# A change to a kernel

A Trainium2 kernel in raw Bass. Each change is traced through the code before it is run; then its result is given, and at the end why.

## The inputs

From the reference program:

~~~python
kernel_name = 'mk_prb_d1_jaxref_r4_92c536'
~~~

The reference program's inputs, by name, type and shape:

~~~text
L0_attn_x: float32 [4, 1024, 256]
L0_attn_W_qkv: float32 [256, 768]
L0_attn_b_qkv: float32 [768]
L0_attn_W_out: float32 [256, 256]
L0_attn_b_out: float32 [256]
L0_ffn_w_gate: float32 [16, 256]
L0_ffn_w1_e: float32 [16, 128, 256]
L0_ffn_w3_e: float32 [16, 128, 256]
L0_ffn_w2_e: float32 [16, 256, 128]
L0_ffn_w1_s: float32 [256, 256]
L0_ffn_w3_s: float32 [256, 256]
L0_ffn_w2_s: float32 [256, 256]
~~~

## The kernel

This version passes the check below. Parts that the changes do not touch are left out, as marked.

~~~python
from contextlib import ExitStack
import numpy as np
import concourse.bass as bass
from concourse import mybir
F32 = mybir.dt.float32
BF16 = mybir.dt.bfloat16
F32R = mybir.dt.float32r
I32, U32 = mybir.dt.int32, mybir.dt.uint32
ALU = mybir.AluOpType
ACT = mybir.ActivationFunctionType
AX = mybir.AxisListType
P = 128
B, T, C = 4, 1024, 256
N = B * T
H, D = 16, 16
NT = N // P
TPB = T // P
CC = C // P
E, F = 16, 128
NS = 2
G, TOPG, TOPK = 4, 2, 4
NX = N * TOPK // P + E
# ... lines 23 to 25 left out
HG = 4
NG = B * H // HG
GR = HG * D
QH = T // 2
VW = D + 1
# ... lines 31 to 34 left out
KR = TERMS * D
MR = PARTS
LANE = 64
SCALE = D ** -0.5
def need(eng, sem, n):
    if isinstance(n, int) and n <= 0:
        return
    eng.wait_ge(sem, n)
# ... lines 43 to 46 left out
    def __init__(self, eng, sem, passed=None):
        self.eng, self.sem, self.passed, self.base, self.n = eng, sem, passed, 0, 0
    def link(self, ins):
        self.n += 1
        ins.then_inc(self.sem, 1)
        self.follow(self.passed)
# ... lines 53 to 65 left out
def steps(eng, n, per, total, work):
    deepest = max(lag for lag, _ in work)
    def round_(j, count=per):
        for s in range(count):
            for lag, part in work:
                k = j * per + s - lag
                if isinstance(k, int) and not 0 <= k < total:
                    continue
                part(k, (s - lag) % per, j + (s - lag) // per)
    round_(0)
# ... lines 76 to 82 stand in the diff
        ps = lambda n, s: ctx.enter_context(nc.psum_tensor(n, s, F32))
        sem = lambda n: ctx.enter_context(nc.semaphore(n))
# ... lines 85 to 90 stand in the diff
        brest = sb("brest", [1, W])
        bparts = [sb(f"bpart{n}", [1, W], BF16) for n in range(3)]
# ... lines 93 to 95 left out
        ident = keep["ident"]
# ... lines 97 to 99 left out
        std = sb("std", [P, NT])
# ... lines 101 to 107 stand in the diff
        qr = sb("qr", [P, 2, 2 * C])
# ... lines 109 to 115 left out
        pT = [ps(f"pT{i}", [P, 512]) for i in range(2)]
        pQ = [ps(f"pQ{i}", [P, 512]) for i in range(2)]
        pV = [ps(f"pV{i}", [P, 512]) for i in range(2)]
        pR = [ps(f"pR{i}", [P, 512]) for i in range(2)]
        x_in = [sem(f"x_in{b}") for b in range(B)]
# ... lines 121 to 123 left out
        dve_own, pool_own = sem("dve_own_a"), sem("pool_own_a")
        var_ok, std_ok, root_ok = sem("var_ok"), sem("std_ok"), sem("root_ok")
        xn_ok, xT_ok, xt_ok = sem("xn_ok"), sem("xT_ok"), sem("xt_ok")
        qk_ok, qks_ok, vg_ok, vs_ok = sem("qk_ok"), sem("qks_ok"), sem("vg_ok"), sem("vs_ok")
        rc_ok, rs_ok, qr_ok, qrT_ok = sem("rc_ok"), sem("rs_ok"), sem("qr_ok"), sem("qrT_ok")
# ... lines 129 to 134 stand in the diff
        block = ctx.enter_context(nc.Block())
        x_tiles = x.rearrange("b (n p) c -> b p n c", p=P)
        TURN, PROJ, ROT, BACK = 2, 3, 4, 6
        @block.sync
        def _(sp):
# ... lines 140 to 145 left out
            sp.dma_start(ropesb[:], rope.rearrange("(n p) a d -> p n a d", p=P)).then_inc(c_in, 16)
            for b in range(1, B):
                sp.dma_start(xs[:, b * TPB:(b + 1) * TPB, :], x_tiles[b]).then_inc(x_in[b], 16)
# ... lines 149 to 154 stand in the diff
            def first_loads(k, t, b):
# ... lines 156 to 161 left out
            def store_parts(k, t, b):
                if t % 4 == 3 and k < NT - TPB:
                    sp.wait_ge(p1_ok, k + 1)
# ... lines 165 to 171 stand in the diff
        def _(pool):
# ... lines 173 to 283 left out
        def _(act):
# ... lines 285 to 296 left out
            def normalise(k, t, b):
                if t == 0:
                    act.wait_ge(root_ok, 1 if isinstance(k, int) and k == 0 else 2)
                need(act, xT_ok, k - 3)
                need(act, xn_out[t % 4], (b * TPB // 4 + t // 4) * 16)
                pick = lambda a: a.rearrange("p a b -> p (a b)")
                nc.scalar.activation(xn[:, t % 4, :], pick(xs[:, bass.ds(k, 1), :]), ACT.Identity,
# ... lines 304 to 311 stand in the diff
                need(act, qr_ok, k - 1)
                nc.scalar.activation(qks[:, t % 2, :], pQ[t % 2][:, :], ACT.Copy).then_inc(qks_ok, 1)
                act.wait_ge(vg_ok, k + 1)
# ... lines 315 to 335 left out
        def _(pe):
# ... lines 337 to 340 left out
            def turn(k, t, b):
                pe.wait_ge(xn_ok, k + 1)
                need(pe, xt_ok, k - 1)
                for c in range(CC):
                    mm = pe.transpose(pT[t % 2][:, c * P:(c + 1) * P], xn[:, t % 4, c * P:(c + 1) * P], ident[:])
                mm.then_inc(xT_ok, 1)
            def project(k, t, b):
                pe.wait_ge(xt_ok, k + 1)
# ... lines 349 to 361 stand in the diff
                pe.wait_ge(qr_ok, k + 1)
# ... lines 363 to 369 left out
    for part in range(PARTS):
# ... lines 371 to 386 left out
    rows = bass.ds(b * TPB, TPB)
# ... lines 388 to 445 left out
        own.link(v.tensor_reduce(keep["wk"][:, rows, :], gb["mw"][:], AX.X, ALU.add))
def running_count(v, own, gb, name):
    for sh, src, dst in ((1, name, "c"), (2, "c", "ex2"), (4, "ex2", "c"), (8, "c", "ms")):
        to = gb[dst][:] if dst == "ms" else gb[dst][:, :, PAD:]
        own.link(v.tensor_tensor(to, gb[src][:, :, PAD:], gb[src][:, :, PAD - sh:PAD - sh + E], ALU.add))
QUADS = 16
# ... lines 452 to 454 left out
SWITCH = (32 - AHEAD) // 2
ROWS1, ROWS0 = SWITCH, SWITCH + 8
# ... lines 457 to 460 left out
    half, pair, qi, par = task // 16, task % 16 // 8, task % 8 // 2, task % 2
    return half, par, pair, qi
def column(task):
    half, par, pair, qi = place_of(task)
# ... lines 465 to 483 left out
        dst = plan["s0" if n % 2 == 0 else "s1"]
# ... lines 485 to 499 left out
    for sh, src, dst in ((1, "nt", "c0"), (2, "c0", "c1"), (4, "c1", "c0"), (8, "c0", "c1")):
# ... lines 501 to 510 left out
    for sh, src, dst in ((1, "pad", "d0"), (2, "d0", "d1"), (4, "d1", "d0"), (8, "d0", "d1")):
# ... lines 512 to 547 left out
    for src, dst, runs, done in ((s_k, kt, K_RUNS, done), (s_q[0], qt[:, 0, :, :], Q_RUNS, done),
                                 (s_q[1], qt[:, 1, :, :], Q_RUNS, late)):
# ... lines 550 to 562 left out
def stage_b(nc, s_q, s_k, s_v, s_o, s_xn, s_xg, w13, w2, w_out, b_out, keep, first):
    with ExitStack() as ctx:
        sb = lambda n, s, d=F32: ctx.enter_context(nc.sbuf_tensor(n, s, d))
        sem = lambda n: ctx.enter_context(nc.semaphore(n))
        qt = [first["qt"], sb("qt1", [P, 2, HG // 2, QH], F32R)]
        kt = first["kt"]
        vt = [first["vt"], sb("vt1", [P, KC, HG * VW])]
        pr = sb("pr", [P, 8, QH])
# ... lines 571 to 579 stand in the diff
        po = ctx.enter_context(nc.psum_tensor("po", [P, 512], F32))
        qk_in = [first["qk_in"], sem("qk_in1")]
        late_in = [first["late_in"], sem("late_in1")]
        v_in = [first["v_in"], sem("v_in1")]
        pre_ok, keep_ok, tot_ok = sem("pre_ok"), sem("keep_ok"), sem("tot_ok")
        st_ok, exp_ok, pv_ok = sem("st_ok"), sem("exp_ok"), sem("pv_ok")
# ... lines 586 to 592 stand in the diff
            ("s0", [P, NT, E], F32), ("s1", [P, NT, E], F32), ("itile", [P, 2], I32), ("ijt", [P, E], I32), ("jt", [P, E], F32), ("pad", [P, E], F32),
# ... lines 594 to 604 left out
        row_in = [sem(f"row_in{i}") for i in range(2)]
# ... lines 606 to 612 stand in the diff
        before = [sum(len(uses(i)) for i in range(k)) for k in range(QUADS + 1)]
        PER = before[QUADS]
        def place(g, k, i):
            return FIRST + g * PER + before[k] + i
        @block.sync
        def _(sp):
            def load(buf, gi):
                load_operands(sp, s_q, s_k, qt[buf], kt[buf], gi, qk_in[buf], late_in[buf])
            def load_v(buf, j, gg):
                load_values(sp, s_v, vt[buf], j, gg, v_in[buf])
            def rows(use, half, buf):
                sp.wait_ge(mx_free, use + 1)
                for par in range(2):
# ... lines 626 to 636 stand in the diff
            rows(FIRST_ROWS, 0, 0)
            store_half(sp, s_q, s_k, first["stg"], B - 1, 1, first["st_out"][1])
            for i in range(2):
# ... lines 640 to 645 stand in the diff
                    if not (isinstance(g, int) and g == 0):
                        sp.wait_ge(st_ok, g * 64)
                        load(1 - gg, (g + 1) % NG)
# ... lines 649 to 661 stand in the diff
                if g == 0:
                    for i in range(2):
                        sp.wait_ge(first["st_out"][i], STORES * 16 * B)
# ... lines 665 to 674 left out
            rounds(sp, NG // 2, body)
            for i in range(2):
# ... lines 677 to 683 stand in the diff
        def _(pool):
            own = Chain(pool, pool_own, passed)
# ... lines 686 to 701 left out
                nc.gpsimd.tensor_copy(plan["slot"][:, sl, :], keep["where"][:, bass.ds(n * TOPK, TOPK)])\
                    .then_inc(slot_ok, 1)
                nc.gpsimd.tensor_copy(plan["rows"][:, sl, :, C:RW], plan["tok"][:, bass.ds(n, 1), :].rearrange("p a k -> p k a"))\
                    .then_inc(slot_ok, 1)
                wait_alone(pool, row_in[sl], 16 * (uses + 1), passed)
                nc.gpsimd.tensor_copy(plan["rows"][:, sl, 1:TOPK, 0:C],
                                      plan["rows"][:, sl, 0:1, 0:C].to_broadcast([P, TOPK - 1, C])).then_inc(slot_ok, 1)
# ... lines 709 to 719 left out
                    planned.link(nc.gpsimd.tensor_copy(plan["rows"][:, :, :, C], ids))
# ... lines 721 to 757 left out
        def _(act):
            def body(j):
                for gg in range(2):
                    g = j * 2 + gg
                    for k in range(QUADS):
                        q = g * QUADS + k
                        need(act, pv_ok, 2 * (q - 1))
                        for i in range(4):
                            act.wait_ge(st_ok, q * 4 + i + 1)
                            nc.scalar.activation(pr[:, (k % 2) * 4 + ORDER[i], :], pst[bank(gg, k, i)][:, :], ACT.Exp,
                                                 scale=SCALE).then_inc(exp_ok, 1)
# ... lines 769 to 785 stand in the diff
                half, col = task // 16, column(task)
                dve.wait_ge(mx_full, use + 1)
                nc.vector.tensor_reduce(mx[:, half, col:col + 1], pm[slot][:, :, :].rearrange("p a n -> p (a n)"),
                                        AX.X, ALU.max).then_inc(mx_free, 1)
            def maxrows(use, slot, half, sent):
# ... lines 791 to 804 stand in the diff
                if use == FIRST_ROWS - 3:
# ... lines 806 to 811 left out
            def body(j):
                for gg in range(2):
                    g = j * 2 + gg
                    for k in range(QUADS):
# ... lines 816 to 819 left out
# ... lines 820 to 840 stand in the diff
# ... lines 841 to 851 left out
            def turn_rows(slot, use, half, n):
                need(pe, mx_free, use - 1)
# ... lines 854 to 865 stand in the diff
                par, pair = h // 2, h % 2
                rows = slice(par * LANE, par * LANE + KR + MR)
# ... lines 868 to 893 left out
            def body(j):
                for gg in range(2):
                    g = j * 2 + gg
                    for k in range(QUADS):
# ... lines 898 to 905 left out
                        for m in range(2):
# ... lines 907 to 911 left out
                            if k == 1 and m == 0:
                                pe.wait_ge(v_in[gg], 16 * (j + 1))
                            if not (isinstance(q, int) and q == 0):
# ... lines 915 to 947 stand in the diff
        sem = lambda n: ctx.enter_context(nc.semaphore(n))
        w13, w2, eid = keep["w13"], keep["w2"], keep["eid"]
        slot, xg, ys = keep["slot"], keep["xg"], keep["ys"]
        xt = sb("xt_c", [P, 2, CC, P])
# ... lines 952 to 957 stand in the diff
        slot_ok = sem("c_slot_ok")
        g_in, y_out, o_out = keep["g_in"], keep["y_out"], keep["o_out"]
        xT_ok, xt_ok, gu_ok, sg_ok, hb_ok, hT_ok, ht_ok, yy_ok, ys_ok = (
            sem("c_" + n) for n in ("xT_ok", "xt_ok", "gu_ok", "sg_ok", "hb_ok", "hT_ok", "ht_ok", "yy_ok", "ys_ok"))
# ... lines 962 to 980 stand in the diff
                wait_alone(pool, g_in[t], 16 * (j + 1), passed)
                if not isinstance(j, int):
                    wait_alone(pool, y_out[t % 4], 16 * (2 * j + t // 4 - 1), passed)
                nc.gpsimd.tensor_copy(slot[:, t:t + 1], xg[:, t, C:RW]).then_inc(slot_ok, 1)
            def store(k, t, j):
                wait_alone(pool, slot_ok, k + 1, passed)
                wait_alone(pool, ys_ok, k + 1, passed)
                pool.indirect_dma_start(
                    out=s_y, out_offset=bass.IndirectOffsetOnAxis(ap=slot[:, t:t + 1], axis=0),
                    in_=ys[:, t % 4, :], in_offset=None).then_inc(y_out[t % 4], 16)
# ... lines 991 to 993 left out
            def turned(k, t, j):
                act.wait_ge(xT_ok, k + 1)
                need(act, gu_ok, k - 1)
                nc.scalar.activation(xt[:, t % 2, :, :], pT[t % 2][:, 0:C].rearrange("p (c n) -> p c n", c=CC),
                                     ACT.Copy).then_inc(xt_ok, 1)
            def silu(k, t, j):
                act.wait_ge(gu_ok, k + 1)
                need(act, hb_ok, k - 1)
                nc.scalar.activation(sg[:, t % 2, :], pG[t % 2][:, 0:F], ACT.Silu).then_inc(sg_ok, 1)
            steps(act, NX // PER, PER, NX, [(0, turned), (UP, silu)])
        @block.vector
        def _(dve):
            def output(k, t, j):
                dve.wait_ge(yy_ok, k + 1)
                need(dve, y_out[t % 4], (2 * j + t // 4) * 16)
                nc.vector.tensor_copy(ys[:, t % 4, :], pY[t % 2][:, 0:C]).then_inc(ys_ok, 1)
            def turned(k, t, j):
                dve.wait_ge(hT_ok, k + 1)
                need(dve, yy_ok, k - 1)
                nc.vector.tensor_copy(ht[:, t % 2, :], pH[t % 2][:, 0:P]).then_inc(ht_ok, 1)
            def gated(k, t, j):
                dve.wait_ge(sg_ok, k + 1)
# ... lines 1016 to 1022 stand in the diff
# ... lines 1023 to 1029 left out
            def turn(k, t, j):
                pe.wait_ge(g_in[t], 16 * (j + 1))
                need(pe, xt_ok, k - 1)
                for c in range(CC):
                    mm = pe.transpose(pT[t % 2][:, c * P:(c + 1) * P], xg[:, t, c * P:(c + 1) * P], ident[:])
                mm.then_inc(xT_ok, 1)
            def up(k, t, j):
                pe.wait_ge(xt_ok, k + 1)
                need(pe, hb_ok, k - 1)
                for c in range(CC):
                    mm = pe.matmul(pG[t % 2][:, 0:2 * F], xt[:, t % 2, c, :],
                                   w13[:, c, chosen(t), :].rearrange("p a n -> p (a n)"),
                                   start=(c == 0), stop=(c == CC - 1))
                mm.then_inc(gu_ok, 1)
            def turn_h(k, t, j):
                pe.wait_ge(hb_ok, k + 1)
                need(pe, ht_ok, k - 1)
                pe.transpose(pH[t % 2][:, 0:P], hb[:, t % 2, :], ident[:]).then_inc(hT_ok, 1)
            def down(k, t, j):
                pe.wait_ge(ht_ok, k + 1)
                need(pe, ys_ok, k - 1)
                pe.matmul(pY[t % 2][:, 0:C], ht[:, t % 2, :],
# ... lines 1052 to 1192 stand in the diff
        sb = lambda n, shape, d=F32: ctx.enter_context(nc.sbuf_tensor(n, shape, d))
        keep = dict(
            sel=sb("sel", [P, NT, E], BF16),
            mk=sb("mk", [P, NT, TOPK, E]),
            wk=sb("wk", [P, NT, TOPK]),
            pre=sb("pre", [P, NT, E]),
            tiles=sb("tiles", [P, NT, E]), tot=sb("tot", [P, E]),
            ones=sb("ones", [P, P], BF16), below=sb("below", [P, P], BF16),
# ... lines 1201 to 1207 stand in the diff
            vt=sb("vt0", [P, KC, HG * VW]),
# ... lines 1209 to 1227 stand in the diff
    cos, sin = np.cos(angle), np.sin(angle)
# ... lines 1229 to 1234 left out
    up = lambda e, s: np.concatenate([np.asarray(e), np.asarray(s).reshape(NS, F, C)], 0).transpose(2, 0, 1)
# ... lines 1236 to 1252 left out
~~~

## The check

Each version is built for the chip and then run in the instruction-level simulator with its race detector on. The run must end, and the outputs must be finite and agree with the reference within bounds. A version can fail by a data race, a semaphore race, a deadlock, NaN or inf, wrong values, a read of memory that it has not written, or a refusal by the build. The simulator fills memory that was never written with NaN and refuses most reads of bytes that still belong to an earlier tile.

## Change 1, to the kernel above

~~~diff
--- before.py
+++ after.py
@@ -76,7 +76,14 @@
     with eng.Fori(1, n) as j:
         round_(j)
     round_(n, deepest)
-def stage_a(nc, x, w_qkvg, b_qkv, rope, s_q, s_k, s_v, s_xn, keep, first):
+def straight(total, per, work):
+    deepest = max(lag for lag, _ in work)
+    for n in range(total + deepest):
+        for lag, part in work:
+            k = n - lag
+            if 0 <= k < total:
+                part(k, k % per, k // per)
+def stage_a(nc, x, w_qkvg, b_qkv, rope, s_q, s_k, s_v, s_xn, s_xt, keep, first):
     W = 3 * C + E
     with ExitStack() as ctx:
         sb = lambda n, s, d=F32: ctx.enter_context(nc.sbuf_tensor(n, s, d))
@@ -85,6 +92,7 @@
         stg = sb("stg", [P, 2, PARTS, 4, 4 * P], F32R)
         vst = sb("vst", [P, 2, H, VW])
         xn = sb("xn_a", [P, 4, C])
+        xt = sb("xt_a", [P, 4, CC, P])
         xs = sb("xs", [P, NT, C])
         wsb = sb("wsb", [P, CC, W])
         brow = sb("brow", [1, W])
@@ -101,7 +109,6 @@
         rstd = sb("rstd", [P, NT])
         nwt = sb("nwt", [P, NT])
         shift = sb("shift", [P, NT])
-        xt = sb("xt_a", [P, 2, CC, P])
         qks = sb("qks", [P, 2, 2 * C])
         rc = sb("rc", [P, 2, 2 * C])
         rs = sb("rs", [P, 2, 2 * C])
@@ -129,6 +136,7 @@
         p1_ok, p2_ok = sem("p1_ok"), sem("p2_ok")
         first["stg"] = stg
         st_out, v_out, xn_out = first["st_out"], first["v_out"], first["xn_out"]
+        xt_out = first["xt_out"]
         lg_ok, ex_ok, ex_used = sem("lg_ok"), sem("ex_ok"), sem("ex_used")
         sel_ok, mats_ok = sem("sel_ok"), sem("mats_ok")
         passed, passed_dve = sem("passed_a"), sem("passed_dve_a")
@@ -149,6 +157,10 @@
             def store_xn(k, t, b):
                 sp.wait_ge(xn_ok, k + 1)
                 sp.dma_start(s_xn[bass.ds(k * P, P), :], xn[:, t % 4, :]).then_inc(xn_out[t % 4], 16)
+            def store_xt(k, t, b):
+                sp.wait_ge(xt_ok, k + 1)
+                sp.dma_start(s_xt.rearrange("(c p) n -> p c n", p=P)[:, :, k * P:(k + 1) * P], xt[:, t % 4, :, :])\
+                    .then_inc(xt_out[t % 4], 16)
             def store_v(k, t, b):
                 sp.wait_ge(vs_ok, k + 1)
                 sp.dma_start(s_v[bass.ds(k * P, P), :, :], vst[:, t % 2, :, :]).then_inc(v_out[t % 2], 16)
@@ -165,7 +177,7 @@
                     sp.wait_ge(p2_ok, k + 1)
                     store_half(sp, s_q, s_k, stg, b, t // 4, st_out[t // 4])
             for k in range(NT + BACK):
-                for lag, part in ((0, store_xn), (PROJ, store_v), (0, first_loads), (BACK, store_parts)):
+                for lag, part in ((0, store_xn), (TURN, store_xt), (PROJ, store_v), (0, first_loads), (BACK, store_parts)):
                     if 0 <= k - lag < NT:
                         part(k - lag, (k - lag) % TPB, (k - lag) // TPB)
         @block.gpsimd
@@ -304,8 +316,9 @@
                                      bias=shift[:, bass.ds(k, 1)], scale=rstd[:, bass.ds(k, 1)]).then_inc(xn_ok, 1)
             def turn(k, t, b):
                 act.wait_ge(xT_ok, k + 1)
-                need(act, vg_ok, k - 1)
-                nc.scalar.activation(xt[:, t % 2, :, :], pT[t % 2][:, 0:C].rearrange("p (c n) -> p c n", c=CC),
+                need(act, vg_ok, k - 3)
+                need(act, xt_out[t % 4], (b * TPB // 4 + t // 4) * 16)
+                nc.scalar.activation(xt[:, t % 4, :, :], pT[t % 2][:, 0:C].rearrange("p (c n) -> p c n", c=CC),
                                      ACT.Copy).then_inc(xt_ok, 1)
             def take(k, t, b):
                 act.wait_ge(qk_ok, k + 1)
@@ -349,13 +362,13 @@
                 need(pe, qks_ok, k - 1)
                 pe.matmul(pQ[t % 2][:, :], ones3[:], bias3[:, 0:2 * C], start=True, stop=False)
                 for c in range(CC):
-                    mm = pe.matmul(pQ[t % 2][:, :], xt[:, t % 2, c, :], wsb[:, c, 0:2 * C],
+                    mm = pe.matmul(pQ[t % 2][:, :], xt[:, t % 4, c, :], wsb[:, c, 0:2 * C],
                                    start=False, stop=(c == CC - 1))
                 mm.then_inc(qk_ok, 1)
                 need(pe, lg_ok, k - 1)
                 pe.matmul(pV[t % 2][:, 0:C + E], ones3[:], bias3[:, 2 * C:W], start=True, stop=False)
                 for c in range(CC):
-                    mm = pe.matmul(pV[t % 2][:, 0:C + E], xt[:, t % 2, c, :], wsb[:, c, 2 * C:W],
+                    mm = pe.matmul(pV[t % 2][:, 0:C + E], xt[:, t % 4, c, :], wsb[:, c, 2 * C:W],
                                    start=False, stop=(c == CC - 1))
                 mm.then_inc(vg_ok, 1)
             def back(k, t, b):
@@ -571,9 +584,7 @@
         mx = sb("mx", [P, 2, 16])
         mp = sb("mp", [P, 2, 2, PARTS, 8], F32R)
         mrow = sb("mrow", [16 * PARTS, 2, P], F32R)
-        osb = sb("osb", [P, QH])
-        rec = sb("rec", [P, 16])
-        on, o_out = keep["on"], keep["o_out"]
+        osb, o_out = keep["osb"], keep["o_out"]
         ident = keep["ident"]
         pm = [ctx.enter_context(nc.psum_tensor(f"pm{i}", [P, 2, 512], F32)) for i in range(2)]
         pst = [ctx.enter_context(nc.psum_tensor(f"pst{i}", [P, 512], F32)) for i in range(3)]
@@ -586,7 +597,7 @@
         mx_full, mx_free = sem("mx_full"), sem("mx_free")
         mp_ok = sem("mp_ok")
         mrow_in = [sem(f"mrow_in{i}") for i in range(2)]
-        osb_ok, rec_ok = sem("osb_ok"), sem("rec_ok")
+        osb_ok = sem("osb_ok")
         pool_own, passed = sem("pool_own_b"), sem("passed_b")
         plan = {n: sb("p_" + n, sh, d) for n, sh, d in (
              ("itok", [P, NT * TOPK], I32), ("tok", [P, NT, TOPK], F32),
@@ -606,7 +617,7 @@
         block = ctx.enter_context(nc.Block())
         def uses(k):
             tasks = [(AHEAD + 2 * k + i) % 32 for i in range(2)]
-            more = {2: ["out"], 10: ["out"], ROWS1: ["rows"], ROWS0: ["rows"]}.get(k, [])
+            more = {ROWS1: ["rows"], ROWS0: ["rows"]}.get(k, [])
             return tasks + more
         FIRST = AHEAD + 1
         FIRST_ROWS = 18
@@ -626,11 +637,12 @@
                     at, n = par * LANE + KR, 8 * PARTS
                     sp.dma_start(qt[buf][at:at + MR, half, :, :].bitcast(F32),
                                  mrow[par * n:(par + 1) * n, half, :].bitcast(F32)).then_inc(mrow_in[half], 16)
-            def store(use, half, j, gg):
-                sp.wait_ge(mx_free, use + 1)
-                dst = s_o[bass.ds((j // 2) * T + half * QH, QH), bass.ds((j % 2) * 2 * GR + gg * GR, GR)]
-                sp.dma_start(dst.rearrange("(n p) c -> p n c", p=P),
-                             on[:, half, :, :, :].rearrange("p n h d -> p n (h d)")).then_inc(o_out[half], 16)
+            def store(u, half, j, gg):
+                sp.wait_ge(osb_ok, u + 1)
+                dst = s_o[bass.ds((j % 2) * 2 * HG + gg * HG, HG), :, bass.ds((j // 2) * T + half * QH, QH)]
+                for h in range(HG):
+                    sp.dma_start(dst[h:h + 1].rearrange("a w t -> (a w) t"), osb[32 * h:32 * h + VW, half, :])\
+                        .then_inc(o_out[half], 16)
             load(1, 1)
             load_v(1, 0, 1)
             store_half(sp, s_q, s_k, first["stg"], B - 1, 0, first["st_out"][0])
@@ -640,6 +652,7 @@
                 sp.wait_ge(first["v_out"][i], 16 * NT // 2)
             for i in range(4):
                 sp.wait_ge(first["xn_out"][i], 16 * NT // 4)
+                sp.wait_ge(first["xt_out"][i], 16 * NT // 4)
             def body(j):
                 for gg in range(2):
                     g = j * 2 + gg
@@ -649,13 +662,13 @@
                         sp.wait_ge(pv_ok, 2 * g * QUADS)
                         load_v(1 - gg, (j + gg) % (NG // 2), 1 - gg)
                     if gg == 1:
-                        store(place(g, 2, 2), 1, j, 0)
+                        store(2 * g - 1, 1, j, 0)
                     elif not (isinstance(j, int) and j == 0):
-                        store(place(g, 2, 2), 1, j - 1, 1)
+                        store(2 * g - 1, 1, j - 1, 1)
                     rows(place(g, ROWS1, 2), 1, gg)
                     if isinstance(g, int):
                         weights(g)
-                    store(place(g, 10, 2), 0, j, gg)
+                    store(2 * g, 0, j, gg)
                     rows(place(g, ROWS0, 2), 0, 1 - gg)
             def weights(g):
                 w_in = keep["w_in"]
@@ -677,7 +690,7 @@
                 sp.wait_ge(plan_out[i], 64 * NT // 2)
             for k in range(FIRST_XG):
                 load_slots(sp, s_xg, keep, k, k)
-            store(FIRST + NG * PER, 1, NG // 2 - 1, 1)
+            store(2 * NG - 1, 1, NG // 2 - 1, 1)
             sp.wait_ge(mrow_in[0], 32 * (NG + 1))
             sp.wait_ge(eid_in, 32)
         @block.gpsimd
@@ -769,17 +782,18 @@
                             if k % 8 == 0 and i == 3:
                                 u = 2 * g + k // 8 - 1
                                 if not (isinstance(u, int) and u < 0):
-                                    take_o(u)
-            def take_o(u):
+                                    take_o(u, 0 if k else 1, g if k else g - 1)
+            def take_o(u, half, outs):
                 act.wait_ge(pv_ok, 16 * (u + 1))
-                nc.scalar.activation(osb[:, :], po[:, :], ACT.Copy).then_inc(osb_ok, 1)
+                need(act, o_out[half], outs * 16 * HG)
+                nc.scalar.activation(osb[:, half, :], po[:, :], ACT.Copy).then_inc(osb_ok, 1)
             act.wait_ge(pre_ok, 1)
             nc.scalar.activation(keep["tiles"][:].rearrange("p n e -> p (n e)"), pst[2][:, :], ACT.Copy)\
                 .then_inc(keep_ok, 1)
             nc.scalar.activation(keep["pre"][:].rearrange("p n e -> p (n e)"), po[:, :], ACT.Copy)\
                 .then_inc(keep_ok, 1)
             rounds(act, NG // 2, body)
-            take_o(2 * NG - 1)
+            take_o(2 * NG - 1, 1, NG - 1)
         @block.vector
         def _(dve):
             def maximum(use, slot, task):
@@ -791,14 +805,6 @@
                 dve.wait_ge(mx_full, use + 1)
                 need(dve, mrow_in[half], 32 * sent)
                 nc.vector.tensor_copy(mrow[:, half, :], pm[slot][0:16 * PARTS, 0, 0:P]).then_inc(mx_free, 1)
-            def normalise(use, slot, half, u, outs):
-                dve.wait_ge(mx_full, use + 1)
-                o = pm[slot][:, 0, :].rearrange("p (m w) -> p m w", w=32)
-                nc.vector.reciprocal(rec[:].unsqueeze(2), o[:, :, D:VW]).then_inc(rec_ok, 1)
-                dve.wait_ge(rec_ok, u + 1)
-                need(dve, o_out[half], outs * 16)
-                nc.vector.tensor_tensor(on[:, half, :, :, :].rearrange("p n h d -> p (n h) d"), o[:, :, 0:D],
-                                        rec[:].unsqueeze(2).to_broadcast([P, 16, D]), ALU.mult).then_inc(mx_free, 1)
             planned = Chain(dve, plan_dve)
             for use in range(FIRST):
                 n = use - (use > FIRST_ROWS)
@@ -820,21 +826,12 @@
                         for i, what in enumerate(uses(k)):
                             use = place(g, k, i)
                             slot = (FIRST + before[k] + i) % 2
-                            if what == "out":
-                                u = 2 * g + k // 8 - 1
-                                half = (k // 8 + 1) % 2
-                                if isinstance(u, int) and u < 0:
-                                    dve.wait_ge(mx_full, use + 1)
-                                    nc.vector.memset(rec[:], 1.0).then_inc(mx_free, 1)
-                                    continue
-                                normalise(use, slot, half, u, g - (1 if half else 0))
-                            elif what == "rows":
+                            if what == "rows":
                                 half = 1 if k == ROWS1 else 0
                                 maxrows(use, slot, half, g if half else g + 1)
                             else:
                                 maximum(use, slot, what)
             rounds(dve, NG // 2, body)
-            normalise(FIRST + NG * PER, (FIRST + NG * PER) % 2, 1, 2 * NG - 1, NG - 1)
         @block.tensor
         def _(pe):
             def scores_max(buf, task, slot, use):
@@ -854,12 +851,6 @@
                 pe.wait_ge(mp_ok, n + 1)
                 pe.matmul(pm[slot][0:16 * PARTS, 0, 0:P], mp[:, half, :, :, :].rearrange("p u a c -> p (u a c)").bitcast(F32),
                           ident[:], start=True, stop=True).then_inc(mx_full, 1)
-            def turn_out(slot, use, u):
-                need(pe, mx_free, use - 1)
-                pe.wait_ge(osb_ok, u + 1)
-                for n in range(4):
-                    mm = pe.transpose(pm[slot][:, 0, n * P:(n + 1) * P], osb[:, n * P:(n + 1) * P], ident[:])
-                mm.then_inc(mx_full, 1)
             def scores(buf, k, i, q):
                 half, kc, h, s = k // 8, k % 8, ORDER[i], 4 * q + i
                 need(pe, exp_ok, s - 1 if buf == 0 and k == 0 and i < 2 else s - 2)
@@ -915,33 +906,20 @@
                                 pb, pk = (gg, k - 1) if k else (1 - gg, QUADS - 1)
                                 pv(pb, pk, q - 1, 2 * g + pk // 8 if k else 2 * g - 1, m)
                         if len(us) == 3:
-                            if us[2] == "out":
-                                u = 2 * g + k // 8 - 1
-                                if isinstance(u, int) and u < 0:
-                                    need(pe, mx_free, place(g, k, 2) - 1)
-                                    pe.transpose(pm[slots[2]][:, 0, 0:P], ident[:], ident[:]).then_inc(mx_full, 1)
-                                else:
-                                    turn_out(slots[2], place(g, k, 2), u)
-                            else:
-                                turn_rows(slots[2], place(g, k, 2), 1 if k == ROWS1 else 0,
-                                          2 * g + (1 if k == ROWS1 else 2))
+                            turn_rows(slots[2], place(g, k, 2), 1 if k == ROWS1 else 0,
+                                      2 * g + (1 if k == ROWS1 else 2))
             for j in range(NG // 2):
                 body(j)
             for part in range(2):
                 pv(1, QUADS - 1, NG * QUADS - 1, 2 * NG - 1, part)
-            end = FIRST + NG * PER
-            turn_out(end % 2, end, 2 * NG - 1)
-BUF_D, EARLY = 8, 4
+BUF_X, BUF_Y = 8, 4
 FIRST_XG = 8
 def load_slots(eng, s_xg, keep, k, t):
     eng.dma_start(keep["xg"][:, t, :], s_xg[bass.ds(k * P, P), :]).then_inc(keep["g_in"][t], 16)
-def load_token_tile(eng, x, s_xn, s_o, keep, k, buf):
-    rows = bass.ds(k * P, P)
-    done = keep["in_ok"][buf]
-    eng.dma_start(keep["xr"][:, buf, :], x.rearrange("b t c -> (b t) c")[rows, :]).then_inc(done, 16)
-    eng.dma_start(keep["xo"][:, buf, 0, :], s_xn[rows, :]).then_inc(done, 16)
-    eng.dma_start(keep["xo"][:, buf, 1, :], s_o[rows, :]).then_inc(done, 16)
-def stage_c(nc, x, s_xn, s_o, s_xg, s_y, keep):
+def load_token_tile(eng, x, keep, k):
+    eng.dma_start(keep["xr"][:, k % BUF_X, :], x.rearrange("b t c -> (b t) c")[k * P:(k + 1) * P, :])\
+        .then_inc(keep["x_in"][k % BUF_X], 16)
+def stage_c(nc, x, s_xt, s_o, s_rec, s_xg, s_y, keep):
     PER, HALF = 8, 4
     with ExitStack() as ctx:
         sb = lambda n, s, d=F32: ctx.enter_context(nc.sbuf_tensor(n, s, d))
@@ -952,6 +930,12 @@
         sg = sb("sg_c", [P, 2, F])
         hb = sb("hb_c", [P, 2, F])
         ht = sb("ht_c", [P, 2, P])
+        sums = sb("sums", [P, QH])
+        recs = sb("recs", [P, QH])
+        rb = sb("rb", [P, 2, QH])
+        sums_in, recs_ok, recs_out = sem("sums_in"), sem("recs_ok"), sem("recs_out")
+        rb_in, on_ok, ot_in = [sem(f"rb_in{i}") for i in range(2)], sem("on_ok"), sem("ot_in")
+        ot, xT = keep["ot"], keep["xT"]
         ident = keep["ident"]
         pT, pG, pH, pY = ([ctx.enter_context(nc.psum_tensor(f"c_{n}{i}", [P, 512], F32)) for i in range(2)]
                           for n in ("pT", "pG", "pH", "pY"))
@@ -962,19 +946,42 @@
         passed = sem("passed_c")
         block = ctx.enter_context(nc.Block())
         UP, HT, DOWN = 1, 3, 4
+        NORM, PIECES = 26, 16
         @block.sync
         def _(sp):
             for i in range(2):
-                sp.wait_ge(o_out[i], 16 * NG)
-            for k in range(EARLY):
-                load_token_tile(sp, x, s_xn, s_o, keep, k, k)
+                sp.wait_ge(o_out[i], 16 * HG * NG)
+            sp.dma_start(sums[:], s_o[:, D, :].rearrange("h (b t) -> h b t", t=QH)).then_inc(sums_in, 16)
+            def load_rows(n):
+                c, b = n // B, n % B
+                sp.dma_start(ot[:, c, b * T:(b + 1) * T],
+                             s_o[c * H // 2:(c + 1) * H // 2, 0:D, b * T:(b + 1) * T]).then_inc(ot_in, 16)
+            def load_recs(n):
+                c, m = n % CC, n // CC
+                if n == 0:
+                    sp.wait_ge(recs_ok, 1)
+                    sp.dma_start(s_rec.rearrange("h (b t) -> (h b) t", t=QH), recs[:]).then_inc(recs_out, 16)
+                    sp.wait_ge(recs_out, 16)
+                need(sp, on_ok, n - 1)
+                rows = s_rec[c * H // 2:(c + 1) * H // 2, m * QH:(m + 1) * QH].unsqueeze(1)
+                sp.dma_start(rb[:, n % 2, :], rows.to_broadcast([H // 2, D, QH])).then_inc(rb_in[n % 2], 16)
             def load(k, t, j):
-                if isinstance(k, int) and k < FIRST_XG:
+                if k % 7 == 4 and k // 7 < 2 * B:
+                    load_rows(k // 7)
+                if k >= NORM and (k - NORM) % 7 == 0 and (k - NORM) // 7 < PIECES:
+                    load_recs((k - NORM) // 7)
+                if k % 7 == 6 and k // 7 < B:
+                    b = k // 7
+                    sp.dma_start(xT[b], s_xt.rearrange("(c p) n -> p c n", p=P)[:, :, b * T:(b + 1) * T])\
+                        .then_inc(keep["xT_in"], 16)
+                if k >= NX - BUF_X:
+                    load_token_tile(sp, x, keep, k - NX + BUF_X)
+                if k < FIRST_XG:
                     return
                 need(sp, xT_ok, k - PER + 1)
                 need(sp, slot_ok, k - PER + 1)
                 load_slots(sp, s_xg, keep, k, t)
-            steps(sp, NX // PER, PER, NX, [(0, load)])
+            straight(NX, PER, [(0, load)])
         @block.gpsimd
         def _(pool):
             def place(k, t, j):
@@ -1016,7 +1023,19 @@
                 need(dve, hT_ok, k - 1)
                 nc.vector.tensor_tensor(hb[:, t % 2, :], pG[t % 2][:, F:2 * F], sg[:, t % 2, :], ALU.mult)\
                     .then_inc(hb_ok, 1)
-            steps(dve, NX // PER, PER, NX, [(DOWN, output), (HT, turned), (UP, gated)])
+            def normalise(k, t, j):
+                if k == 4:
+                    dve.wait_ge(sums_in, 16)
+                    nc.vector.reciprocal(recs[:], sums[:]).then_inc(recs_ok, 1)
+                n, late = divmod(k - NORM - 4, 7)
+                if late or not 0 <= n < PIECES:
+                    return
+                c, m = n % CC, n // CC
+                cols = slice(m * QH, (m + 1) * QH)
+                dve.wait_ge(ot_in, 16 * 2 * B)
+                dve.wait_ge(rb_in[n % 2], 16 * (n // 2 + 1))
+                nc.vector.tensor_tensor(ot[:, c, cols], ot[:, c, cols], rb[:, n % 2, :], ALU.mult).then_inc(on_ok, 1)
+            straight(NX, PER, [(DOWN, output), (HT, turned), (UP, gated), (0, normalise)])
         @block.tensor
         def _(pe):
             pe.wait_ge(keep["w_in"], 64)
@@ -1052,141 +1071,117 @@
                           w2[:, chosen(t), :].rearrange("p a n -> p (a n)"),
                           start=True, stop=True).then_inc(yy_ok, 1)
             steps(pe, NX // PER, PER, NX, [(0, look_up), (0, turn), (DOWN, down), (HT, turn_h), (UP, up)])
-def stage_d(nc, x, s_xn, s_o, s_y, out, keep):
-    PER, HALF, BUF = 8, 4, BUF_D
-    used = lambda t, j, n: j * PER // n + t // n
+def stage_d(nc, x, s_y, out, keep):
     with ExitStack() as ctx:
         sb = lambda n, s, d=F32: ctx.enter_context(nc.sbuf_tensor(n, s, d))
         sem = lambda n: ctx.enter_context(nc.semaphore(n))
         w13, w2, wo, bo = keep["w13"], keep["w2"], keep["w_out"], keep["b_out"]
-        xr, xo, in_ok = keep["xr"], keep["xo"], keep["in_ok"]
-        xot = sb("xot", [P, BUF, 4, P])
-        yg = sb("yg", [P, BUF, TOPK, C])
-        acc = sb("acc", [P, 2, C])
-        sg = sb("sg_d", [P, 2, NS, F])
-        hb = sb("hb_d", [P, 2, NS, F])
-        ht = sb("ht_d", [P, 2, NS, P])
-        ys = sb("ys_d", [P, 2, C])
-        ident = keep["ident"]
-        pT, pG, pH, pA = ([ctx.enter_context(nc.psum_tensor(f"d_{n}{i}", [P, 512], F32)) for i in range(2)]
-                          for n in ("pT", "pG", "pH", "pA"))
-        yg_in = [sem(f"yg_in{i}") for i in range(BUF)]
-        y_out = [sem(f"yd_out{i}") for i in range(2)]
-        xT_ok, xt_ok, gu_ok, sg_ok, hb_ok, hT_ok, ht_ok, pa_ok, acc_ok, ys_ok = (
-            sem("d_" + n) for n in ("xT_ok", "xt_ok", "gu_ok", "sg_ok", "hb_ok", "hT_ok", "ht_ok",
-                                    "pa_ok", "acc_ok", "ys_ok"))
-        dve_own, passed = sem("dve_own_d"), sem("passed_d")
+        xT, ot, xr, x_in = keep["xT"], keep["ot"], keep["xr"], keep["x_in"]
+        yg = sb("yg", [P, BUF_Y, TOPK, C])
+        acc = sb("acc", [P, 4, C])
+        sg = sb("sg_d", [P, 2, QH])
+        hT = sb("hT_d", [P, 2, NS, QH])
+        ys = sb("ys_d", [P, 4, C])
+        pG, pA = ([ctx.enter_context(nc.psum_tensor(f"d_{n}{i}", [P, 512], F32)) for i in range(4)]
+                  for n in ("pG", "pA"))
+        yg_in = [sem(f"yg_in{i}") for i in range(BUF_Y)]
+        y_out = [sem(f"yd_out{i}") for i in range(4)]
+        gate_ok, up_ok, sg_ok, h_ok, pa_ok, acc_ok, ys_ok = (
+            sem("d_" + n) for n in ("gate_ok", "up_ok", "sg_ok", "h_ok", "pa_ok", "acc_ok", "ys_ok"))
+        dve_own = sem("dve_own_d")
         block = ctx.enter_context(nc.Block())
         od = out.rearrange("b t c -> (b t) c")
-        UP, HT, SUM, DOWN = 1, 3, 3, 4
+        PER, SUM, DOWN = 4, 2, 4
         @block.sync
         def _(sp):
-            def load(k, t, j):
-                if isinstance(k, int) and k < EARLY:
-                    return
-                need(sp, xT_ok, k - BUF + 1)
-                need(sp, acc_ok, k - BUF + 1)
-                load_token_tile(sp, x, s_xn, s_o, keep, k, t % BUF)
-            def load_y(k, t, j):
-                if isinstance(k, int) and k == 0:
-                    for i in range(4):
-                        sp.wait_ge(keep["y_out"][i], 16 * NX // 4)
-                need(sp, acc_ok, k - BUF + 1)
-                rows = s_y[bass.ds(k * P * TOPK, P * TOPK), :].rearrange("(p r) c -> p r c", r=TOPK)
-                sp.dma_start(yg[:, t % BUF, :, :], rows).then_inc(yg_in[t % BUF], 16)
-            def store(k, t, j):
+            for i in range(4):
+                sp.wait_ge(keep["y_out"][i], 16 * NX // 4)
+            def load(k, t, g):
+                need(sp, acc_ok, k - BUF_Y + 1)
+                rows = s_y[k * P * TOPK:(k + 1) * P * TOPK, :].rearrange("(p r) c -> p r c", r=TOPK)
+                sp.dma_start(yg[:, k % BUF_Y, :, :], rows).then_inc(yg_in[k % BUF_Y], 16)
+                if k >= BUF_X:
+                    need(sp, acc_ok, k - BUF_X + 1)
+                    load_token_tile(sp, x, keep, k)
+            def store(k, t, g):
                 sp.wait_ge(ys_ok, k + 1)
-                sp.dma_start(od[bass.ds(k * P, P), :], ys[:, t % 2, :]).then_inc(y_out[t % 2], 16)
-            steps(sp, NT // PER, PER, NT, [(0, load), (0, load_y), (DOWN + 1, store)])
-            for i in range(2):
-                sp.wait_ge(y_out[i], 16 * NT // 2)
+                sp.dma_start(od[k * P:(k + 1) * P, :], ys[:, k % 4, :]).then_inc(y_out[k % 4], 16)
+            straight(NT, PER, [(0, load), (DOWN + 1, store)])
+            for i in range(4):
+                sp.wait_ge(y_out[i], 16 * NT // 4)
         @block.scalar
         def _(act):
-            def turned(k, t, j):
-                act.wait_ge(xT_ok, k + 1)
-                need(act, pa_ok, k - BUF + 1)
-                nc.scalar.activation(xot[:, t % BUF, :, :], pT[t % 2][:, :].rearrange("p (k n) -> p k n", k=4), ACT.Copy)\
-                    .then_inc(xt_ok, 1)
-            def silu(k, t, j):
-                act.wait_ge(gu_ok, k + 1)
-                need(act, hb_ok, k - 1)
-                nc.scalar.activation(sg[:, t % 2, :, :],
-                                     pG[t % 2][:, :].rearrange("p (s g f) -> p s g f", s=NS, g=2)[:, :, 0, :], ACT.Silu)\
-                    .then_inc(sg_ok, 1)
-            steps(act, NT // PER, PER, NT, [(0, turned), (UP, silu)])
+            def silu(k, t, g):
+                if t % 2:
+                    return
+                u = k // 2
+                act.wait_ge(gate_ok, u + 1)
+                need(act, h_ok, u - 1)
+                nc.scalar.activation(sg[:, u % 2, :], pG[u % 2 * 2][:, :], ACT.Silu).then_inc(sg_ok, 1)
+            straight(NT, PER, [(0, silu)])
         @block.vector
         def _(dve):
             own = Chain(dve, dve_own)
             v = nc.vector
-            def output(k, t, j):
+            def gated(k, t, g):
+                if t % 2:
+                    return
+                u = k // 2
+                dve.wait_ge(up_ok, u + 1)
+                dve.wait_ge(sg_ok, u + 1)
+                need(dve, pa_ok, 4 * (g - 1))
+                v.tensor_tensor(hT[:, g % 2, u % 2, :], pG[u % 2 * 2 + 1][:, :], sg[:, u % 2, :], ALU.mult)\
+                    .then_inc(h_ok, 1)
+            def output(k, t, g):
                 dve.wait_ge(pa_ok, k + 1)
                 dve.wait_ge(acc_ok, k + 1)
-                need(dve, y_out[t % 2], used(t, j, 2) * 16)
-                v.tensor_tensor(ys[:, t % 2, :], pA[t % 2][:, 0:C], acc[:, t % 2, :], ALU.add).then_inc(ys_ok, 1)
-            def turned(k, t, j):
-                dve.wait_ge(hT_ok, k + 1)
-                need(dve, pa_ok, k - 1)
-                v.tensor_copy(ht[:, t % 2, :, :], pH[t % 2][:, 0:NS * P].rearrange("p (s n) -> p s n", s=NS))\
-                    .then_inc(ht_ok, 1)
-            def gated(k, t, j):
-                dve.wait_ge(sg_ok, k + 1)
-                need(dve, hT_ok, k - 1)
-                v.tensor_tensor(hb[:, t % 2, :, :],
-                                pG[t % 2][:, :].rearrange("p (s g f) -> p s g f", s=NS, g=2)[:, :, 1, :],
-                                sg[:, t % 2, :, :], ALU.mult).then_inc(hb_ok, 1)
-            def combine(k, t, j):
-                own.base, own.n = k * TOPK, 0
-                dve.wait_ge(in_ok[t % BUF], 48 * (used(t, j, BUF) + 1))
-                need(dve, ys_ok, k - 1)
-                own.link(v.tensor_tensor(acc[:, t % 2, :], xr[:, t % BUF, :], bo[:], ALU.add))
-                dve.wait_ge(yg_in[t % BUF], 16 * (used(t, j, BUF) + 1))
+                need(dve, y_out[k % 4], k // 4 * 16)
+                v.tensor_tensor(ys[:, k % 4, :], pA[k % 4][:, 0:C], acc[:, k % 4, :], ALU.add).then_inc(ys_ok, 1)
+            def combine(k, t, g):
+                dve.wait_ge(x_in[k % BUF_X], 16 * (k // BUF_X + 1))
+                need(dve, ys_ok, k - 3)
+                own.link(v.tensor_tensor(acc[:, k % 4, :], xr[:, k % BUF_X, :], bo[:], ALU.add))
+                dve.wait_ge(yg_in[k % BUF_Y], 16 * (k // BUF_Y + 1))
                 for n in range(TOPK):
-                    w = keep["wk"][:, bass.ds(k, 1), n:n + 1].rearrange("p a b -> p (a b)")
-                    ins = v.scalar_tensor_tensor(out=acc[:, t % 2, :], in0=yg[:, t % BUF, n, :], scalar=w,
-                                                 in1=acc[:, t % 2, :], op0=ALU.mult, op1=ALU.add)
+                    ins = v.scalar_tensor_tensor(out=acc[:, k % 4, :], in0=yg[:, k % BUF_Y, n, :],
+                                                 scalar=keep["wk"][:, k, n:n + 1], in1=acc[:, k % 4, :],
+                                                 op0=ALU.mult, op1=ALU.add)
                     if n < TOPK - 1:
                         own.link(ins)
                 ins.then_inc(acc_ok, 1)
-            steps(dve, NT // PER, PER, NT, [(DOWN, output), (HT, turned), (UP, gated), (SUM, combine)])
+            straight(NT, PER, [(0, gated), (DOWN, output), (SUM, combine)])
         @block.tensor
         def _(pe):
-            def turn(k, t, j):
-                pe.wait_ge(in_ok[t % BUF], 48 * (used(t, j, BUF) + 1))
-                need(pe, xt_ok, k - 1)
-                for n in range(4):
-                    mm = pe.transpose(pT[t % 2][:, n * P:(n + 1) * P],
-                                      xo[:, t % BUF, n // 2, (n % 2) * P:(n % 2 + 1) * P], ident[:])
-                mm.then_inc(xT_ok, 1)
-            def up(k, t, j):
-                pe.wait_ge(xt_ok, k + 1)
-                need(pe, hb_ok, k - 1)
+            def up(k, t, g):
+                if t % 2:
+                    return
+                u, b = k // 2, k // TPB
+                if k % TPB == 0:
+                    pe.wait_ge(keep["xT_in"], 16 * B)
+                need(pe, h_ok, u - 1)
+                for gu, done in enumerate((gate_ok, up_ok)):
+                    for c in range(CC):
+                        mm = pe.matmul(pG[u % 2 * 2 + gu][:, :], w13[:, c, E + u % 2, gu * F:(gu + 1) * F],
+                                       xT[b][:, c, g % 2 * QH:(g % 2 + 1) * QH], start=(c == 0), stop=(c == CC - 1))
+                    mm.then_inc(done, 1)
+            def down(k, t, g):
+                pe.wait_ge(h_ok, 2 * g + 2)
+                need(pe, ys_ok, k - 3)
                 for c in range(CC):
-                    mm = pe.matmul(pG[t % 2][:, :], xot[:, t % BUF, c, :],
-                                   w13[:, c, E:E + NS, :].rearrange("p s n -> p (s n)"),
-                                   start=(c == 0), stop=(c == CC - 1))
-                mm.then_inc(gu_ok, 1)
-            def turn_h(k, t, j):
-                pe.wait_ge(hb_ok, k + 1)
-                need(pe, ht_ok, k - 1)
+                    pe.matmul(pA[k % 4][:, 0:C], ot[:, c, k * P:(k + 1) * P], wo[:, c, :], start=(c == 0), stop=False)
                 for n in range(NS):
-                    mm = pe.transpose(pH[t % 2][:, n * P:(n + 1) * P], hb[:, t % 2, n, :], ident[:])
-                mm.then_inc(hT_ok, 1)
-            def down(k, t, j):
-                pe.wait_ge(ht_ok, k + 1)
-                need(pe, ys_ok, k - 1)
-                for c in range(CC):
-                    pe.matmul(pA[t % 2][:, 0:C], xot[:, t % BUF, 2 + c, :], wo[:, c, :], start=(c == 0), stop=False)
-                for n in range(NS):
-                    mm = pe.matmul(pA[t % 2][:, 0:C], ht[:, t % 2, n, :], w2[:, E + n, :], start=False,
-                                   stop=(n == NS - 1))
+                    mm = pe.matmul(pA[k % 4][:, 0:C], hT[:, g % 2, n, t * P:(t + 1) * P], w2[:, E + n, :],
+                                   start=False, stop=(n == NS - 1))
                 mm.then_inc(pa_ok, 1)
-            steps(pe, NT // PER, PER, NT, [(0, turn), (DOWN, down), (HT, turn_h), (UP, up)])
+            straight(NT, PER, [(0, up), (DOWN, down)])
 def program(nc, x, w_qkvg, b_qkv, rope, w13, w2, w_out, b_out, out):
     s_q = nc.dram_tensor("s_q", [2, B, PARTS, D, H, QH], F32).ap()
     s_k = nc.dram_tensor("s_k", [B, PARTS, D, H, T], F32).ap()
     s_v = nc.dram_tensor("s_v", [N, H, VW], F32).ap()
     s_xn = nc.dram_tensor("s_xn", [N, C], F32).ap()
-    s_o = nc.dram_tensor("s_o", [N, C], F32).ap()
+    s_xt = nc.dram_tensor("s_xt", [C, N], F32).ap()
+    s_o = nc.dram_tensor("s_o", [H, VW, N], F32).ap()
+    s_rec = nc.dram_tensor("s_rec", [H, N], F32).ap()
     s_xg = nc.dram_tensor("s_xg", [NX * P, RW], F32).ap()
     s_y = nc.dram_tensor("s_y", [N * TOPK + E * P, C], F32).ap()
     with ExitStack() as ctx:
@@ -1201,7 +1196,8 @@
             where=sb("where", [P, NT * TOPK], U32),
             eid=sb("eid", [1, 2 * P], I32),
             ident=sb("ident", [P, P]),
-            in_ok=[ctx.enter_context(nc.semaphore(f"in_ok{i}")) for i in range(BUF_D)],
+            xT_in=ctx.enter_context(nc.semaphore("xT_in")),
+            x_in=[ctx.enter_context(nc.semaphore(f"xr_in{i}")) for i in range(BUF_X)],
             w_in=ctx.enter_context(nc.semaphore("w_in_c")))
         first = dict(
             qt=sb("qt0", [P, 2, HG // 2, QH], F32R), kt=[sb(f"kt{i}", [P, HG // 2, T], F32R) for i in range(2)],
@@ -1209,19 +1205,22 @@
             qk_in=ctx.enter_context(nc.semaphore("qk_in0")),
             st_out=[ctx.enter_context(nc.semaphore(f"st_out{i}")) for i in range(2)],
             v_out=[ctx.enter_context(nc.semaphore(f"v_out{i}")) for i in range(2)],
+            xt_out=[ctx.enter_context(nc.semaphore(f"xt_out{i}")) for i in range(4)],
             xn_out=[ctx.enter_context(nc.semaphore(f"xn_out{i}")) for i in range(4)],
             late_in=ctx.enter_context(nc.semaphore("late_in0")), v_in=ctx.enter_context(nc.semaphore("v_in0")))
-        stage_a(nc, x, w_qkvg, b_qkv, rope, s_q, s_k, s_v, s_xn, keep, first)
+        stage_a(nc, x, w_qkvg, b_qkv, rope, s_q, s_k, s_v, s_xn, s_xt, keep, first)
         keep.update(w13=sb("w13s", [P, CC, E + NS, 2 * F]), w2=sb("w2s", [P, E + NS, C]),
-                    w_out=sb("wos", [P, CC, C]), b_out=sb("bos", [P, C]), on=sb("on", [P, 2, 4, HG, D]),
+                    w_out=sb("wos", [P, CC, C]), b_out=sb("bos", [P, C]), osb=sb("osb", [P, 2, QH]),
                     xg=sb("xg", [P, FIRST_XG, RW]), slot=sb("slot_c", [P, FIRST_XG], U32), ys=sb("ys_c", [P, 4, C]),
                     g_in=[ctx.enter_context(nc.semaphore(f"g_in{i}")) for i in range(FIRST_XG)],
                     o_out=[ctx.enter_context(nc.semaphore(f"o_out{i}")) for i in range(2)],
                     y_out=[ctx.enter_context(nc.semaphore(f"yc_out{i}")) for i in range(4)])
         stage_b(nc, s_q, s_k, s_v, s_o, s_xn, s_xg, w13, w2, w_out, b_out, keep, first)
-        keep.update(xr=sb("xr", [P, BUF_D, C]), xo=sb("xo", [P, BUF_D, 2, C]))
-        stage_c(nc, x, s_xn, s_o, s_xg, s_y, keep)
-        stage_d(nc, x, s_xn, s_o, s_y, out, keep)
+        keep.update(xr=sb("xr", [P, BUF_X, C]), ot=sb("ot", [P, CC, N]))
+        free = [t[:].bitcast(F32) for t in first["kt"]] + [first["qt"][:].rearrange("p a b t -> p a (b t)").bitcast(F32)]
+        keep.update(xT=free + [sb("xT3", [P, CC, T])[:]])
+        stage_c(nc, x, s_xt, s_o, s_rec, s_xg, s_y, keep)
+        stage_d(nc, x, s_y, out, keep)
 def rope_table():
     inv = (1.0 / ROPE_BASE ** (np.arange(0, D, 2, dtype=np.float32) / np.float32(D))).astype(np.float32)
     angle = (np.arange(T, dtype=np.float32)[:, None] * inv[None, :]).astype(np.float64)
~~~

### Trace

1. The diff in order.
- `straight` is a plain Python loop over k. Stage a gets `s_xt`, and `xt` becomes 4 slots placed after `xn`. `store_xt` and `xt_out[4]` are new.
- The ACT `turn` and the PE matmuls of stage a index `t % 4`.
- Stage b drops `on`, `rec`, the "out" uses, `turn_out` and `normalise`. `osb` becomes [P, 2, 512] in `keep`, stored raw into `s_o` [H, VW, N].
- Stage c adds `sums`, `recs`, `rb`, `ot`, `xT`, with `sums_in`, `recs_ok`, `recs_out`, `rb_in`, `on_ok`, `ot_in`. SP and DVE move to `straight`, and DVE gets a `normalise` at lag 0.
- Stage d is rewritten on transposed activations, with 4 pG and 4 pA banks.
- `program` makes the new DRAM tensors, `xT` aliases over `first["kt"]` and `first["qt"]`, and new semaphores.

2. Stage a, `xt` reuse. Can ACT overwrite slot t%4 too soon? For k=4 it needs `vg_ok` ≥ 1 (project 0 done) and `xt_out[0]` ≥ 16 (store 0 landed). For k=31, `vg_ok` ≥ 28 covers project 27, and b=3, t=7 gives (6+1)*16=112, the seven earlier stores of slot 3. That matches the slot's history. Store k-2 is issued in SP iteration k after `xn_ok` k+1, so turn(k) waits on SP iteration k-2, which wants only normalise(k-2). No cycle shows there, though ACT's own `steps` list is left out.

3. Stage a ends with `xt` stores possibly in flight, while `keep.update` reuses the addresses. The leading stage-a buffers lie under w13/w2 and, if PARTS is 3, reach into `osb` (offset 58368 against xt's end at 59520). Weight loads follow SP's `xt_out` waits on the same queue. The first `osb` write is take_o(0) at g=0, k=8, i=3, after `st_ok` of half-1 scores. Those need the max rows that SP sends after the `xt_out` waits. The transitive order holds for either PARTS.

4. Stage b counts. PER was 32+4=36 and is now 32+2=34, still even, so `slot = (FIRST + before[k] + i) % 2` stays consistent across g. "rows" stays at index 2. `place` is shared by the SP, DVE and PE call sites printed. The removed `rec_ok` has no printed waiter left, and `osb_ok` still rises once per take_o.

5. `osb` reuse and `o_out`. take_o(2g) waits `o_out[0]` ≥ 64g, and there are g earlier half-0 stores of four DMAs at 16 each. take_o(2g-1) waits `o_out[1]` ≥ 64(g-1), likewise exact. Each wait is for every increment so far, and the next store is behind `osb_ok`, so no partial count can satisfy it. The final value is 64*16=1024, equal to `16 * HG * NG`. Heads (j%2)*8+gg*4+h at partitions 32h..32h+16 agree with the 32-wide groups the old normalise read.

6. Aliases. kt is [P,2,1024] and qt is [P,2,2,512], rearranged to [P,2,1024], so four views serve B=4. Could a stage-b prefetch still be writing them? At g=15 `load(0, 0)` runs. The wrap-around max tasks (AHEAD+2k+i)%32 read that buffer on PE in both halves, and SP waits `mrow_in[0]` 32*(NG+1) at the end. The exact PE waits are left out, but the readers require that data, so nothing printed gives a fault.

7. Space in stage d, in bytes. `keep` start is about 16448, `first` 26752, `update` 74816 with RW=257. Then xr 8192, ot 32768, xT3 8192, and locals 16384+4096+4096+8192+4096=36864. The sum is 204032, against about 208 KiB, so it fits by more than 8 KiB. Stage c's locals are smaller. Stage d's PSUM is eight [P,512] fp32 tensors, eight banks.

8. Stage c, SP order. `load` at k issues `load_rows(k // 7)` when k%7==4 and k//7 < 8:
- k=4 → n=0, k=11 → 1, k=18 → 2, k=25 → 3
- k=32 → 4, k=39 → 5, k=46 → 6, k=53 → 7

For k ≥ 8, SP then blocks on `need(sp, xT_ok, k - PER + 1)`, that is k-7, and the same for `slot_ok`. Reaching k=53 needs iteration 52 passed, so `xT_ok` ≥ 45.

9. Stage c, DVE order. At k=4 it waits `sums_in` 16 (SP issued that at the start) and sets `recs_ok`. SP's load_recs(0) at k=26 waits for that. SP gets to k=26 when `xT_ok` is 18, which DVE at iteration 4 or later permits. That part closes.

10. The first piece: `divmod(k - NORM - 4, 7)` with NORM=26 gives (0, 0) at k=30. DVE then executes `dve.wait_ge(ot_in, 16 * 2 * B)` = 128, meaning all eight load_rows have landed, n=7 at SP k=53 included. Can the rest of the kernel carry SP there while DVE is held?

11. DVE in iteration 30 has done output(26), turned(27) and gated(29), then normalise(30) blocks. Thus `ys_ok`=27, `ht_ok`=28, `hb_ok`=30.
PE iteration 31: turn(31), down(27) needs `ht_ok` ≥ 28 (met), turn_h(28) needs `hb_ok` ≥ 29 (met), up(30) needs `hb_ok` ≥ 29 (met).
PE iteration 32: turn(32) raises `xT_ok` to 33, then down(28) does `pe.wait_ge(ht_ok, k + 1)` = 29. `ht_ok` stays 28, since only DVE's turned(28), in iteration 31, raises it. PE stops.

12. With `xT_ok` fixed at 33, SP passes k-7 ≤ 33, so iteration 40 at most; iteration 41 needs 34. It has issued load_rows 0 to 5, so `ot_in` tops out at 6*16=96, under 128. No other printed instruction increments `ot_in`. Cycle: DVE waits on SP's k=46 and k=53 loads, SP waits on PE's turns, PE waits on DVE's `ht_ok`. Nothing depends on timing, as each queue runs in order and the counts are fixed.

13. Could PE run further ahead? Its list puts turn first and down second in each iteration, so only turn(32) gets ahead. The `steps` form changes neither order nor counts. SP cannot skip either, as `need` with a positive integer always waits.

14. Remaining places. `rb` is guarded by `on_ok` n-1 and `rb_in`. In stage d, `acc` uses `ys_ok` k-3 for 4 slots, and hT waits `pa_ok` 4(g-1) for 2 slots. down(4g) at iteration 4g+4 needs h_ok 2g+2, available after iteration 4g+2. These close, but stage d is never reached.

15. Weighing: stages a and b show no fault in the printed lines. The stage c cycle of steps 10 to 12 is certain on every schedule. The forecast is a hang at DVE's `ot_in` wait, at k=30.

Verdict before the run: it deadlocks (chance of passing: 3 in 100).

### Result

The version deadlocked.

~~~text
DeadlockException: Deadlock detected!
simulate(): machine quiescent with 5 timeline(s) still parked — deadlock:
  Core 0: PL waits for DVE, DVE waits for SP, SP waits for PL.
  The program has branches, so an instruction said to be still to come may never run.
  Core 0: PL is stuck at I-11461 (EventSemaphore, just before kernel.py:995): c_ys_ok (Sem226) is 27 and must be >= 28. DVE I-11879 (TensorCopy, kernel.py:1016) would add 1, but comes 3 instructions after I-11875, where DVE is stuck; 116 more instructions would add to it.
  Core 0: DVE is stuck at I-11875 (EventSemaphore, just before kernel.py:1037): ot_in (Sem216) is 96 and must be >= 128. SP I-10957 (DMACopy, kernel.py:957) would add 16, but comes 14 instructions after I-10936, where SP is stuck; 1 more instruction would add to it.
  Core 0: SP is stuck at I-10936 (DMACopy, kernel.py:918): c_slot_ok (Sem217) is 31 and must be >= 32. PL I-11371 (TensorCopy, kernel.py:991) adds 1 on each pass of its loop, and PL is stuck in that loop at I-11461; 7 more instructions would add to it.
  Core 0: PE is stuck at I-13231 (RegisterAlu, just before kernel.py:1070): c_ht_ok (Sem224) is 28 and must be >= 29. DVE I-11882 (TensorCopy, kernel.py:1020) would add 1, but comes 5 instructions after I-11875, where DVE is stuck; 115 more instructions would add to it.
  Core 0: ACT is stuck at I-11559 (RegisterAlu, just before kernel.py:1009): c_gu_ok (Sem220) is 31 and must be >= 32. PE I-13270 (Matmult, kernel.py:1059) adds 1 on each pass of its loop, and PE is stuck in that loop at I-13231; 8 more instructions would add to it.
~~~

## Trying a fix

Steps 10 to 12 found it: DVE holds `ot_in` at 96 of 128. SP stops on `c_slot_ok` 31 of 32, hence at k=39, because Pool's store lacks `c_ys_ok` 28; PE lacks `c_ht_ok` 29. All eight `load_rows` must be issued before DVE's first piece.

~~~diff
--- before.py
+++ after.py
@@ -967,6 +967,6 @@
                 sp.dma_start(rb[:, n % 2, :], rows.to_broadcast([H // 2, D, QH])).then_inc(rb_in[n % 2], 16)
             def load(k, t, j):
-                if k % 7 == 4 and k // 7 < 2 * B:
-                    load_rows(k // 7)
+                if k % 3 == 1 and k // 3 < 2 * B:
+                    load_rows(k // 3)
                 if k >= NORM and (k - NORM) % 7 == 0 and (k - NORM) // 7 < PIECES:
                     load_recs((k - NORM) // 7)
~~~

The eight loads now leave at k = 1, 4, up to 22. SP reaches k=22 with `xT_ok` and `slot_ok` at 14, long before DVE's iteration 30, and `ot_in` still ends at 128. Each `load_recs` precedes its piece by four iterations, within what a held DVE permits. The remaining risk is a hidden fault in the later pieces, the `xT` aliases or the rewritten stage d, whose printed counts close. Chance of passing: 78 in 100.

The patched version passed the check.

The run confirms that the hang is gone and that the later pieces, the `xT` aliases and stage d pass the check with it; the patched version was not run on a chip. The patch cures the fault: every wait keeps its count, and nothing of the change is given up. With the wait kept at 128, the last of the eight loads may leave as late as SP's iteration 39, which by the messages SP reaches with DVE held; Pool's `steps` list is left out.

## Why change 1 failed

The rule comes from the code: each queue runs in order, so a wait must not need a load that its issuer reaches only after the waiter's own later work. Before the change, DVE's printed stage c parts waited directly for no load of SP's. The debugging-hangs page of the Trainium skill lists unsatisfiable semaphore waits as a cause of hangs, so a chip would hang too (not run).

The trace in hindsight. The forecast of the hang was right, and steps 8, 10 and 11 decided it. Step 9's "DVE at iteration 4 or later permits" is too loose: with DVE stopped at iteration 4, `ht_ok` would be 2, PE would stop at down(2) and `xT_ok` would end at 7, not 18. That part still closes, since DVE sets `recs_ok` at k=4 and its first own wait for a `load_recs` is in its iteration 30.

Step 12's "iteration 40 at most" is a true but loose bound, from `xT_ok` alone: SP stops earlier, in iteration 39, on Pool's count. Step 12 is false in "SP waits on PE's turns": SP waits on Pool, which waits on DVE's `ys_ok`. Six loads are issued either way, so 96 stands.

Step 13 overlooks `look_up`, which comes first in PE's list, though `turn` still precedes `down`. Step 2's "wants only normalise(k-2)" is too narrow, since `store_xt(k-4)` in that SP iteration also waits for `xt_ok` k-3.

The end of `xt` in step 3 is for a `PARTS` of 3, which is not printed, step 6 rested on PE waits left out, and step 7 assumed an `RW` of 257. The trace named no second fault, and the patched version, which runs through stage d, met none.

To carry over. When a change gives one in-order engine a wait for a whole batch of loads, find the loader's iteration for the last load. Then check how far every throttling semaphore, Pool's included, lets the loader run once the waiting engine is frozen.
